# A change to a kernel

A Trainium2 kernel in raw Bass. Each change is traced through the code before it is run; then its result is given, and at the end why.

## The inputs

From the reference program:

~~~python
kernel_name = 'mk_macaron_d1_jaxref_r8_3f3598'
~~~

The reference program's inputs, by name, type and shape:

~~~text
L0_attn_x: float32 [2, 1024, 128]
L0_attn_q_w1: float32 [128, 128]
L0_attn_q_b1: float32 [128]
L0_attn_q_w2: float32 [128, 128]
L0_attn_q_b2: float32 [128]
L0_attn_k_w1: float32 [128, 128]
L0_attn_k_b1: float32 [128]
L0_attn_k_w2: float32 [128, 128]
L0_attn_k_b2: float32 [128]
L0_attn_v_w: float32 [128, 128]
L0_attn_v_b: float32 [128]
L0_attn_g_w: float32 [128, 128]
L0_attn_g_b: float32 [128]
L0_attn_p_w: float32 [128, 128]
L0_attn_p_b: float32 [128]
L0_ffn_cn_w1: float32 [128, 128]
L0_ffn_cn_b1: float32 [128]
L0_ffn_cn_w2: float32 [128, 64]
L0_ffn_cn_b2: float32 [64]
L0_ffn_cn_w3: float32 [64, 32]
L0_ffn_cn_b3: float32 [32]
L0_ffn_cn_w4: float32 [32, 1]
L0_ffn_cn_b4: float32 [1]
L0_ffn_gc_w1: float32 [128, 64]
L0_ffn_gc_b1: float32 [64]
L0_ffn_gc_w2: float32 [64, 32]
L0_ffn_gc_b2: float32 [32]
L0_ffn_gc_w3: float32 [32, 1]
L0_ffn_gc_b3: float32 [1]
L0_ffn_adaptive_range: float32 [1]
~~~

## The kernel

This version passes the check below. Parts that the changes do not touch are left out, as marked.

~~~python
import concourse.bass as bass
import concourse.mybir as mybir
from concourse.alu_op_type import AluOpType as ALU
from contextlib import ExitStack
B, N, D, H = 2, 1024, 128, 16
HD = D // H
SLOTS = B * N // D
T = N // SLOTS
GROUPS, GS = 4, SLOTS // 4
GW = GS * D
CYCLES = 3
ITEMS = CYCLES * GROUPS
SCALE = HD ** -0.5
EPS = 1e-5
EXP_TOP = 2.0 ** 60
BASE_COUPLING = 0.1
EARLY = dict(ident=(0, 128), w1=(128, 256), w1t=(256, 384), vec=(384, 400), sel=(400, 402))
NET = dict(w2=(0, 64), w3=(64, 128), w4=(128, 132), gc1=(132, 196), gc2=(196, 228), gc3=(228, 229))
ATT = dict(q1=(0, 128), k1=(128, 256), v=(256, 384), g=(384, 512), q2=(512, 640), k2=(640, 768),
           p=(768, 896), mask=(896, 1024), ones=(1024, 1152))
C1, C2, PROD, SUM, AB2, TURN2, BASE, DIR, PART, AB3 = 0, 1, 2, 3, 4, 6, 8, 10, 12, 14
VEC = dict(b1=0, b2=1, b3=2, q1=3, k1=4, v=5, b4=6, gc1=7, gc2=8, gc3=9, range=10)
ROWS = dict(g=0, q2=1, k2=2, p=3)
def width(table):
    return max(end for _, end in table.values())
def build(nc, x, early, net, att, rows, out):
    f32, bf16 = mybir.dt.float32, mybir.dt.bfloat16
    ACT = mybir.ActivationFunctionType
    scratch = nc.dram_tensor("x_mid_scratch", (B * N, D), f32).ap()
    with ExitStack() as ctx:
        def sb(name, shape, dt=f32):
            return ctx.enter_context(nc.sbuf_tensor(name, shape, dt))
        def sem(name):
            return ctx.enter_context(nc.semaphore(name))
# ... lines 35 to 38 left out
        def E(name):
            return early_sb[:, EARLY[name][0]:EARLY[name][1]]
        def W(name, parts=128):
            return net_sb[0:parts, NET[name][0]:NET[name][1]]
        def A(name):
            return att_sb[:, ATT[name][0]:ATT[name][1]]
        def vec(name, parts=128):
            at = EARLY["vec"][0] + VEC[name]
            return early_sb[0:parts, at:at + 1]
        ident = E("ident")
# ... lines 49 to 59 left out
        x_in = sb("x_in", [128, SLOTS, D])
# ... lines 61 to 63 left out
        ln = sb("ln", [128, SLOTS, D])
# ... lines 65 to 72 left out
        small = sb("small", [128, 3 * GROUPS, 4, GS])
# ... lines 74 to 76 left out
        tf = sb("tf", [128, 2 * ITEMS, GS])
        coef = sb("coef", [128, 2, 16, GROUPS, GS])
# ... lines 79 to 82 left out
        h1k = sb("h1k", [128, B, SLOTS, T])
        vT = sb("vT", [128, B, SLOTS, T])
        gate = sb("gate", [128, SLOTS, D])
        qk = sb("qk", [128, 8, GS, D])
        am = sb("am", [128, B, D])
        ai = sb("ai", [128, B, D])
        zr = sb("zr", [128, B, D])
        zi = sb("zi", [128, B, D])
        mix = sb("mix", [128, B, D])
        og = sb("og", [128, H, SLOTS, HD])
        ogT = sb("ogT", [128, H, D])
        bank = [ctx.enter_context(nc.psum_tensor(f"bank{i}", [128, 512], f32)) for i in range(8)]
        trans_ps = bank[0:2]
# ... lines 96 to 98 left out
        x_loaded = [sem(f"x_loaded{g}") for g in range(GROUPS)]
        early_loaded, net_loaded, att_loaded, rows_loaded = (
            sem(n) for n in ("early_loaded", "net_loaded", "att_loaded", "rows_loaded"))
        x_mid_stored, x_att_loaded, out_stored = (sem(n) for n in ("x_mid_stored", "x_att_loaded", "out_stored"))
        ones_ready, consts_ready, signs_ready, bias_rows_ready, pool_step, dve_step = (
            sem(n) for n in ("ones_ready", "consts_ready", "signs_ready", "bias_rows_ready", "pool_step", "dve_step"))
        alpha_ready, terms_ready, straight_ready = (sem(n) for n in ("alpha_ready", "terms_ready", "straight_ready"))
        stats_ready, moments_ready, rstd_ready, ln_ready, tln_ready = (
            sem(n) for n in ("stats_ready", "moments_ready", "rstd_ready", "ln_ready", "tln_ready"))
        trans_done, trans_read, pq_done, pq_read = (
            sem(n) for n in ("trans_done", "trans_read", "pq_done", "pq_read"))
        coupling_ready, rot_ready, finish_coef_ready, twisted_ready = (
            sem(n) for n in ("coupling_ready", "rot_ready", "finish_coef_ready", "twisted_ready"))
        pre_ready, l2_done, gelu2_done, l3_done, gelu3_done, l4_done, tanh_done = (
            sem(n) for n in ("pre_ready", "l2_done", "gelu2_done", "l3_done", "gelu3_done", "l4_done", "tanh_done"))
        gf_pe, gf_act, x_mid_ready, x_out_ready = (sem(n) for n in ("gf_pe", "gf_act", "x_mid_ready", "x_out_ready"))
        proj1_done, proj1_read, qk_done, exp_done, clamp_done, log_done, soft_done = (
            sem(n) for n in ("proj1_done", "proj1_read", "qk_done", "exp_done", "clamp_done", "log_done",
                             "soft_done"))
        a_done, am_ready, zsum_done, mix_ready, mixed_done, og_ready, proj_done, x_att_ready = (
            sem(n) for n in ("a_done", "am_ready", "zsum_done", "mix_ready", "mixed_done", "og_ready",
                             "proj_done", "x_att_ready"))
        def use_ln(f, g):
            return 24 * f + (0, 1, 3, 5)[g]
        def use_pre(f, s):
            return 24 * f + ((2, 4, 6, 7)[s] if s < GROUPS else GROUPS + s)
        def use_ln_att(g):
            return 16 + g
        def use_og(hg):
            return 20 + hg
        LN_SRC = [x_in, x_mid, x_att]
        def group(t, g):
            return t[:, GS * g:GS * g + GS]
        block = ctx.enter_context(nc.Block())
        @block.sync
        def _(sp):
            x_v = x.rearrange("(p s) f -> p s f", p=128)
            for g in range(GROUPS):
                sp.dma_start(group(x_in, g), x_v[:, GS * g:GS * g + GS, :]).then_inc(x_loaded[g], 16)
            sp.dma_start(rows_sb[:, :], rows).then_inc(rows_loaded, 16)
            sp.dma_start(att_sb[:, :], att).then_inc(att_loaded, 16)
# ... lines 140 to 155 left out
        def _(pool):
            steps = [0]
            def then(ins):
                steps[0] += 1
                ins.then_inc(pool_step, 1)
                pool.wait_ge(pool_step, steps[0])
            def rstd(n):
                mv, o = moments[:, n], small[:, n]
                pool.wait_ge(moments_ready, n + 1)
                nc.gpsimd.tensor_scalar(o[:, 0], mv[:, :, 0], -1.0, 0.0, ALU.mult, ALU.add)
                then(nc.gpsimd.tensor_scalar(o[:, 1], mv[:, :, 1], 1.0, EPS, ALU.mult, ALU.add))
                then(nc.gpsimd.tensor_tensor(o[:, 2], o[:, 1], minus_half[:, :], ALU.pow))
                nc.gpsimd.tensor_tensor(o[:, 3], o[:, 2], o[:, 0], ALU.mult).then_inc(rstd_ready, 1)
            def rotate(f, g):
                pool.wait_ge(coupling_ready, 2 * GROUPS * f + g + 1)
                for j in range(GS):
                    at = GS * g + j
                    last = nc.gpsimd.tensor_scalar(rot[:, at], pq[:, at, 0], coef[:, f, C1, g, j:j + 1],
                                                   -1.0, ALU.mult, ALU.mult)
                then(last)
                nc.gpsimd.tensor_tensor(group(rot, g), group(rot, g), group(pq, g)[:, :, 1],
                                        ALU.add).then_inc(rot_ready, 1)
            def finish_terms(f):
                def rows(first, count=1):
                    return coef[:, f, first:first + count].rearrange("p r g j -> p r (g j)")
                pool.wait_ge(coupling_ready, 2 * GROUPS * (f + 1))
                pool.wait_ge(alpha_ready, f + 1)
                nc.gpsimd.tensor_tensor(rows(PROD), rows(C1), rows(C2), ALU.mult)
                then(nc.gpsimd.tensor_tensor(rows(SUM), rows(C1), rows(C2), ALU.add))
                for row, src, by, plus in ((AB2, PROD, -0.5, 0.5), (AB2 + 1, SUM, 0.5, 0.0),
                                           (TURN2, SUM, -0.5, 0.0), (TURN2 + 1, PROD, -0.5, 0.5)):
                    last = nc.gpsimd.tensor_scalar(rows(row), rows(src), by, plus, ALU.mult, ALU.add)
                then(last)
                nc.gpsimd.tensor_scalar(rows(DIR, 2), rows(TURN2, 2), range_03, 0.0, ALU.mult, ALU.add)
                then(nc.gpsimd.tensor_scalar(rows(BASE, 2), rows(TURN2, 2), alpha[:, f:f + 1], 0.0,
                                             ALU.mult, ALU.add))
                nc.gpsimd.tensor_tensor(rows(BASE, 2), rows(BASE, 2), rows(AB2, 2),
                                        ALU.add).then_inc(terms_ready, 1)
            def scale_twisted(f, g):
                pool.wait_ge(tln_ready, GROUPS * f + g + 1)
                pool.wait_ge(finish_coef_ready, GROUPS * f + g + 1)
                for j in range(GS):
                    t = tln[:, GS * g + j]
                    last = nc.gpsimd.tensor_scalar(t, t, coef[:, f, AB3 + 1, g, j:j + 1], 0.0,
                                                   ALU.mult, ALU.add)
                last.then_inc(twisted_ready, 1)
# ... lines 202 to 204 left out
            for g in range(GROUPS):
                rstd(g)
            pool.wait_ge(rows_loaded, 16)
            pool.wait_ge(early_loaded, 16)
            then(nc.gpsimd.tensor_copy(row_hi[:, :], rows_sb[:, :]))
            then(nc.gpsimd.tensor_tensor(row_rest[:, :], rows_sb[:, :], row_hi[:, :], ALU.subtract))
# ... lines 211 to 215 left out
            then(nc.gpsimd.tensor_scalar(row_part[:, :], row_rest[:, :], ident[0:3, 2:3], 0.0, ALU.mult, ALU.add))
            nc.gpsimd.tensor_tensor(bias_rows[0:3, :], row_pick[:, :], row_part[:, :],
                                    ALU.add).then_inc(bias_rows_ready, 1)
            pool.wait_ge(bias_rows_ready, 1)
            for g in range(GROUPS):
                rotate(0, g)
            finish_terms(0)
            scale_twisted(0, 0)
            for g in range(GROUPS):
                if g + 1 < GROUPS:
                    scale_twisted(0, g + 1)
                rstd(GROUPS + g)
            for g in range(GROUPS):
                rstd(2 * GROUPS + g)
            for g in range(GROUPS):
                rotate(1, g)
            finish_terms(1)
            for g in range(GROUPS):
                scale_twisted(1, g)
        @block.scalar
        def _(act):
            act.dma_start(early_sb[:, :], early).then_inc(early_loaded, 16)
            act.dma_start(net_sb[:, :], net).then_inc(net_loaded, 16)
            nc.scalar.preload_act_table_set("gelu_and_others")
            def take_transposed(use, dst, func=ACT.Identity, bias=0.0):
                act.wait_ge(trans_done, use + 1)
                nc.scalar.activation(dst, trans_ps[use % 2][:, :], func, bias=bias).then_inc(trans_read, 1)
            def gelu1(f, s):
                n = ITEMS * f + s
                if n >= 2:
                    act.wait_ge(l2_done, n - 1)
                take_transposed(use_pre(f, s), h1[:, n % 2], ACT.Gelu, vec("b1"))
            def gelu2(f, s):
                n = ITEMS * f + s
                act.wait_ge(l2_done, n + 1)
                if n >= 2:
                    act.wait_ge(l3_done, n - 1)
                nc.scalar.activation(h2[:, n % 2], l2_ps[:, 0:GW // 2], ACT.Gelu,
                                     bias=vec("b2")).then_inc(gelu2_done, 1)
            def gelu3(f, s):
                n = ITEMS * f + s
                act.wait_ge(l3_done, n + 1)
                if n >= 2:
                    act.wait_ge(l4_done, n - 1)
                nc.scalar.activation(h3[:, n % 2], l3_ps[:, 0:GW // 4], ACT.Gelu,
                                     bias=vec("b3")).then_inc(gelu3_done, 1)
            def tanh(f, s):
                n = ITEMS * f + s
                act.wait_ge(l4_done, n + 1)
                nc.scalar.activation(tf[:, n], l4_ps[:, 0:GS], ACT.Tanh, bias=half_b4, scale=0.5
                                     ).then_inc(tanh_done, 1)
            def take_ln(f, g):
                act.wait_ge(trans_done, use_ln(f, g) + 1)
                for b in range(B):
                    src = trans_ps[use_ln(f, g) % 2][:, :].rearrange("p (s b t) -> p b s t", s=GS, b=B)[:, b]
                    dst = lnT[:, GW * g:GW * g + GW].rearrange("p (s b t) -> p b s t", s=GS, b=B)[:, b]
                    last = nc.scalar.activation(dst, src, ACT.Identity, accum_out=token_sum[:, f, g, b:b + 1])
                last.then_inc(trans_read, 1)
            def normalise(n):
                act.wait_ge(rstd_ready, n + 1)
                layer, g = divmod(n, GROUPS)
                act.wait_ge((x_mid_ready, x_att_ready)[layer - 1], g + 1)
                for j in range(GS):
                    last = nc.scalar.activation(ln[:, GS * g + j], LN_SRC[layer][:, GS * g + j], ACT.Identity,
                                                scale=small[:, n, 2, j:j + 1], bias=small[:, n, 3, j:j + 1])
                last.then_inc(ln_ready, 1)
            def twist(f, g):
                src = group(ln, g).rearrange("p s (q e) -> p s q e", q=4)
                dst = group(tln, g).rearrange("p s (q e) -> p s q e", q=4)
                nc.scalar.activation(dst[:, :, 0:4:3], src[:, :, 2:0:-1], ACT.Identity)
                nc.scalar.activation(dst[:, :, 1:3], src[:, :, 3::-3], ACT.Identity,
                                     scale=-1.0).then_inc(tln_ready, 1)
            def context_step(f, k):
                act.wait_ge(gf_pe, 3 * f + k + 1)
                if k == 0:
                    ins = nc.scalar.activation(gf[0:64, f, 2:4], gf_ps[0:64, 8:10], ACT.Gelu, bias=vec("gc1", 64),
                                               scale=1.0 / N)
                elif k == 1:
                    wide = gf_ps[0:32, 16:18].unsqueeze(2).to_broadcast([32, B, T])
                    ins = nc.scalar.activation(g2x[:, f, :].rearrange("p (b t) -> p b t", b=B), wide, ACT.Gelu,
                                               bias=vec("gc2", 32))
                else:
                    ins = nc.scalar.activation(gf[:, f, 6:7], gf_ps[:, 24:25], ACT.Tanh, bias=half_gb3, scale=0.5)
                ins.then_inc(gf_act, 1)
            def ffn(f):
                for g in range(2):
                    if f:
                        normalise(2 * GROUPS + g)
                for g in range(2):
                    take_ln(f, g)
                for k in range(GROUPS):
                    if k >= 1:
                        gelu2(f, k - 1)
                    gelu1(f, k)
                    if k >= 2:
                        tanh(f, k - 2)
                    if k >= 1:
                        gelu3(f, k - 1)
                    if k == 2:
                        context_step(f, 1)
                    if k + 2 < GROUPS:
                        if f:
                            normalise(2 * GROUPS + k + 2)
                        take_ln(f, k + 2)
                    if k in (1, 2):
                        context_step(f, 2 * k - 2)
                gelu1(f, GROUPS)
                for k in range(GROUPS, ITEMS + 2):
                    if k < ITEMS + 1:
                        gelu2(f, k - 1)
                    tanh(f, k - 2)
                    if k + 1 < ITEMS:
                        gelu1(f, k + 1)
                    if k < ITEMS + 1:
                        gelu3(f, k - 1)
                    if GROUPS <= k < 2 * GROUPS:
                        twist(f, k - GROUPS)
            act.wait_ge(early_loaded, 16)
            for dst, src, by in ((half_b4, "b4", 0.5), (half_gb3, "gc3", 0.5), (range_07, "range", 0.7),
                                 (range_03, "range", 0.3)):
                ins = nc.scalar.activation(dst, vec(src), ACT.Identity, scale=by)
            ins.then_inc(consts_ready, 1)
            for p in (0, 96):
# ... lines 339 to 343 left out
            def take_proj1(g, i):
                dst, bias = ((h1q, vec("q1")), (h1k, vec("k1")), (vT, vec("v")), (gate, 0.0))[i]
                act.wait_ge(proj1_done, 4 * g + i + 1)
                if i == 3:
                    d, src = group(dst, g).rearrange("p s e -> p (s e)"), bank[2 + i][:, :]
                else:
                    d = dst[:, :, GS * g:GS * g + GS, :].rearrange("p b s t -> p s b t")
                    src = bank[2 + i][:, :].rearrange("p (s b t) -> p s b t", s=GS, b=B)
                nc.scalar.activation(d, src, ACT.Gelu, bias=bias).then_inc(proj1_read, 1)
# ... lines 353 to 378 left out
        def _(dve):
            steps = [0]
            def then(ins):
                steps[0] += 1
                ins.then_inc(dve_step, 1)
                dve.wait_ge(dve_step, steps[0])
            def bn_stats(n):
                layer, g = divmod(n, GROUPS)
                if layer == 0:
                    dve.wait_ge(x_loaded[g], 16)
                else:
                    dve.wait_ge((x_mid_ready, x_att_ready)[layer - 1], g + 1)
                for j in range(GS):
                    last = nc.vector.bn_stats(stats[:, n, j], LN_SRC[layer][:, GS * g + j])
                last.then_inc(stats_ready, 1)
                dve.wait_ge(stats_ready, n + 1)
                for j in range(GS):
                    last = nc.vector.bn_aggr(moments[:, n, j], stats[:, n, j])
                last.then_inc(moments_ready, 1)
            def normalise(g):
                dve.wait_ge(rstd_ready, g + 1)
                for j in range(GS):
                    last = nc.vector.tensor_scalar(ln[:, GS * g + j], x_in[:, GS * g + j],
                                                   small[:, g, 2, j:j + 1], small[:, g, 3, j:j + 1],
                                                   ALU.mult, ALU.add)
                last.then_inc(ln_ready, 1)
            def take_pq(f, g):
                for half in range(2):
                    dve.wait_ge(pq_done, 2 * (GROUPS * f + g) + half + 1)
                    at = GS * g + 2 * half
                    nc.vector.tensor_copy(pq[:, at:at + 2].rearrange("p s k e -> p (s k e)"),
                                          pq_ps[half][:, :]).then_inc(pq_read, 1)
            def update(f, s):
                cycle, g = divmod(s, GROUPS)
                dve.wait_ge(tanh_done, ITEMS * f + s - GROUPS + 1)
                nc.vector.tensor_scalar(coef[:, f, C1 + cycle - 1, g], tf[:, ITEMS * f + s - GROUPS], range_03,
                                        alpha[:, f:f + 1], ALU.mult, ALU.add).then_inc(coupling_ready, 1)
                dve.wait_ge(coupling_ready, 2 * GROUPS * f + s - GROUPS + 1)
                if cycle == 2:
                    dve.wait_ge(rot_ready, GROUPS * f + g + 1)
                for j in range(GS):
                    at = GS * g + j
                    if cycle == 1:
                        turn, base = pq[:, at, 1], pq[:, at, 0]
                    else:
                        turn, base = rot[:, at], pre[:, at]
                    nc.vector.scalar_tensor_tensor(
                        pre[:, at], turn, coef[:, f, C1 + cycle - 1, g, j:j + 1], base,
                        ALU.mult, ALU.add).then_inc(pre_ready, 1)
            def finish_coef(f, g):
                dve.wait_ge(tanh_done, ITEMS * f + 2 * GROUPS + g + 1)
                dve.wait_ge(terms_ready, f + 1)
                t = tf[:, ITEMS * f + 2 * GROUPS + g].unsqueeze(1).to_broadcast([128, 2, GS])
                then(nc.vector.tensor_tensor(coef[:, f, PART:PART + 2, g], coef[:, f, DIR:DIR + 2, g], t,
                                             ALU.mult))
                nc.vector.tensor_tensor(coef[:, f, AB3:AB3 + 2, g], coef[:, f, PART:PART + 2, g],
                                        coef[:, f, BASE:BASE + 2, g], ALU.add).then_inc(finish_coef_ready, 1)
            def finish_straight(f, g):
                src, dst = ((x_in, x_mid), (x_att, x_out))[f]
                dve.wait_ge(finish_coef_ready, GROUPS * f + g + 1)
                for j in range(GS):
                    at = GS * g + j
                    last = nc.vector.scalar_tensor_tensor(
                        dst[:, at], ln[:, at], coef[:, f, AB3, g, j:j + 1], src[:, at], ALU.mult, ALU.add)
                last.then_inc(straight_ready, 1)
            def finish_twisted(f, g):
                dst = (x_mid, x_out)[f]
                dve.wait_ge(straight_ready, GROUPS * f + g + 1)
                dve.wait_ge(twisted_ready, GROUPS * f + g + 1)
                nc.vector.tensor_tensor(group(dst, g), group(dst, g), group(tln, g),
                                        ALU.add).then_inc((x_mid_ready, x_out_ready)[f], 1)
            def ffn_cycles(f):
                dve.wait_ge(consts_ready, 1)
                dve.wait_ge(gf_act, 3 * f + 3)
                nc.vector.tensor_scalar(alpha[:, f:f + 1], gf[:, f, 6:7], range_07, BASE_COUPLING,
                                        ALU.mult, ALU.add).then_inc(alpha_ready, 1)
                dve.wait_ge(alpha_ready, f + 1)
                for s in range(GROUPS, ITEMS):
                    update(f, s)
                finish_coef(f, 0)
                finish_straight(f, 0)
                for g in range(GROUPS):
                    if g + 1 < GROUPS:
                        finish_coef(f, g + 1)
                        finish_straight(f, g + 1)
                    finish_twisted(f, g)
                    if f == 0:
                        bn_stats(GROUPS + g)
            bn_stats(0)
            bn_stats(1)
            for g in range(GROUPS):
                normalise(g)
                if g + 2 < GROUPS:
                    bn_stats(g + 2)
                if g == 2:
                    take_pq(0, 0)
            for g in range(1, GROUPS):
                take_pq(0, g)
            ffn_cycles(0)
            def mix_first(b):
                dve.wait_ge(a_done, b + 1)
                nc.vector.tensor_tensor(am[:, b], bank[6 + b][:, 0:D], A("mask"), ALU.mult).then_inc(am_ready, 1)
            def mix_second(b):
                dve.wait_ge(zsum_done, b + 1)
                nc.vector.tensor_scalar(zr[:, b], bank[6 + b][:, D:2 * D], float(D), None, ALU.add)
                dve.wait_ge(am_ready, b + 1)
                then(nc.vector.tensor_tensor(ai[:, b], am[:, b], ident, ALU.add))
                then(nc.vector.reciprocal(zi[:, b], zr[:, b]))
                nc.vector.tensor_tensor(mix[:, b], ai[:, b], zi[:, b], ALU.mult).then_inc(mix_ready, 1)
            dve.wait_ge(att_loaded, 16)
            for n in range(8 + 3):
                if n >= 3:
                    dve.wait_ge(log_done, n - 2)
                    e = qk[:, n - 3].rearrange("p s e -> p (s e)")
                    nc.vector.tensor_tensor(e, e, soft_ps[(n - 3) % 6][:, :], ALU.max).then_inc(soft_done, 1)
                if n < 8:
                    dve.wait_ge(exp_done, n + 1)
                    e = qk[:, n].rearrange("p s e -> p (s e)")
                    nc.vector.tensor_scalar(e, e, EXP_TOP, None, ALU.min).then_inc(clamp_done, 1)
                if n == 8:
                    mix_first(0)
# ... lines 500 to 503 left out
            for g in range(GROUPS):
                dve.wait_ge(mixed_done, g + 1)
                nc.vector.tensor_tensor(og[:, :, GS * g:GS * g + GS, :].rearrange("p h j n -> p j h n"),
                                        bank[2 + g][:, :].rearrange("p (j h n) -> p j h n", j=GS, h=H),
                                        group(gate, g).rearrange("p j (h n) -> p j h n", h=H),
                                        ALU.mult).then_inc(og_ready, 1)
            dve.wait_ge(x_att_loaded, 16 * B)
            for hg in range(GROUPS):
                dve.wait_ge(proj_done, hg + 1)
                r = group(x_att, hg).rearrange("p h e -> p (h e)")
                nc.vector.tensor_tensor(r, bank[2 + hg][:, :], r, ALU.add).then_inc(x_att_ready, 1)
                bn_stats(2 * GROUPS + hg)
            for g in range(GROUPS):
                take_pq(1, g)
            ffn_cycles(1)
        @block.tensor
        def _(pe):
            def keep_warm(free_bank, times):
                for _ in range(times):
                    nc.tensor.matmul(free_bank[:, 0:128], ones_bf[:, :], ones_bf[:, :], start=True, stop=True)
            def transpose_group(use, tiles, first_ready=None):
                if use >= 2:
                    pe.wait_ge(trans_read, use - 1)
                for j, tile in enumerate(tiles):
                    if first_ready is not None:
                        pe.wait_ge(pre_ready, first_ready + j)
                    last = nc.tensor.transpose(trans_ps[use % 2][:, D * j:D * j + D], tile, ident)
                last.then_inc(trans_done, 1)
            def transpose_ln(layer, g, use):
                pe.wait_ge(ln_ready, GROUPS * layer + g + 1)
                transpose_group(use, [ln[:, GS * g + j] for j in range(GS)])
            def products_pq(f, g):
                pe.wait_ge(trans_read, use_ln(f, g) + 1)
                for half in range(2):
                    if f or g:
                        pe.wait_ge(pq_read, 2 * (GROUPS * f + g) + half - 1)
                    for j in range(2):
                        at = D * (GS * g + 2 * half + j)
                        last = nc.tensor.matmul(pq_ps[half][:, 2 * D * j:2 * D * (j + 1)], lnT[:, at:at + D],
                                                early_sb[:, EARLY["w1"][0]:EARLY["w1t"][1]],
                                                start=True, stop=True)
                    last.then_inc(pq_done, 1)
            def transpose_pre(f, s):
                cycle, g = divmod(s, GROUPS)
                if cycle == 0:
                    pe.wait_ge(pq_read, 2 * (GROUPS * f + g) + 2)
                    tiles = [pq[:, GS * g + j, 0] for j in range(GS)]
                    transpose_group(use_pre(f, s), tiles)
                else:
                    tiles = [pre[:, GS * g + j] for j in range(GS)]
                    transpose_group(use_pre(f, s), tiles, first_ready=GS * (2 * GROUPS * f + s - GROUPS) + 1)
            def layer2(f, s):
                n = ITEMS * f + s
                pe.wait_ge(trans_read, use_pre(f, s) + 1)
                if n:
                    pe.wait_ge(gelu2_done, n)
                if n == ITEMS:
                    pe.wait_ge(x_att_ready, 3)
                for half in range(2):
                    last = nc.tensor.matmul(l2_ps[64 * half:64 * half + 64, 0:GW // 2], W("w2"),
                                            h1[:, n % 2, GW // 2 * half:GW // 2 * (half + 1)],
                                            start=True, stop=True)
                last.then_inc(l2_done, 1)
            def layer3(f, s):
                n = ITEMS * f + s
                pe.wait_ge(gelu2_done, n + 1)
                if n:
                    pe.wait_ge(gelu3_done, n)
                if n == ITEMS:
                    pe.wait_ge(x_att_ready, 4)
                for half in range(2):
                    last = nc.tensor.matmul(l3_ps[64 * half:64 * half + 64, 0:D], W("w3"),
                                            h2[:, n % 2, D * half:D * half + D], start=True, stop=True)
                last.then_inc(l3_done, 1)
            def layer4(f, s):
                n = ITEMS * f + s
                pe.wait_ge(gelu3_done, n + 1)
                if n:
                    pe.wait_ge(tanh_done, n)
                nc.tensor.matmul(l4_ps[:, 0:GS], h3[:, n % 2], W("w4"), start=True, stop=True).then_inc(l4_done, 1)
            def context_step(f, k):
                if k == 0:
                    pe.wait_ge(trans_read, use_ln(f, GROUPS - 1) + 1)
                    for g in range(GROUPS):
                        ins = nc.tensor.matmul(gf_ps[0:64, 8:10], W("gc1"), token_sum[:, f, g],
                                               start=(g == 0), stop=(g == GROUPS - 1))
                else:
                    pe.wait_ge(gf_act, 3 * f + k)
                    if k == 1:
                        ins = nc.tensor.matmul(gf_ps[0:32, 16:18], W("gc2", 64), gf[0:64, f, 2:4],
                                               start=True, stop=True)
                    else:
                        ins = nc.tensor.matmul(gf_ps[:, 24:25], g2x[:, f], W("gc3", 32), start=True, stop=True)
                ins.then_inc(gf_pe, 1)
            def ffn(f):
                transpose_ln(2 * f, 0, use_ln(f, 0))
                transpose_ln(2 * f, 1, use_ln(f, 1))
                products_pq(f, 0)
                for k in range(GROUPS):
                    transpose_pre(f, k)
                    if k >= 2:
                        layer4(f, k - 2)
                    if k >= 1:
                        layer3(f, k - 1)
                    if k == 2:
                        context_step(f, 1)
                    if k + 2 < GROUPS:
                        transpose_ln(2 * f, k + 2, use_ln(f, k + 2))
                    if k + 1 < GROUPS:
                        products_pq(f, k + 1)
                    if k in (1, 2):
                        context_step(f, 2 * k - 2)
                    layer2(f, k)
                transpose_pre(f, GROUPS)
                for k in range(GROUPS, ITEMS + 2):
                    if k + 1 < ITEMS:
                        transpose_pre(f, k + 1)
                    layer4(f, k - 2)
                    if k < ITEMS + 1:
                        layer3(f, k - 1)
                    if k < ITEMS:
                        layer2(f, k)
            def biased(dst, row, tiles, weights):
                bias = bias_rows[:, D * ROWS[row]:D * ROWS[row] + D].unsqueeze(1).to_broadcast([128, GS, D])
                nc.tensor.matmul(dst[:, :].rearrange("p (j e) -> p j e", j=GS), ones_bf[:, :], bias,
                                 start=True, stop=False, skip_group_check=True)
                for j, tile in enumerate(tiles):
                    last = nc.tensor.matmul(dst[:, D * j:D * j + D], tile, weights, start=False,
                                            stop=(j == GS - 1), skip_group_check=True)
                return last
# ... lines 634 to 638 left out
            ffn(0)
            pe.wait_ge(gelu2_done, ITEMS)
            pe.wait_ge(gelu3_done, ITEMS)
            pe.wait_ge(att_loaded, 16)
            pe.wait_ge(bias_rows_ready, 1)
            transpose_ln(1, 0, use_ln_att(0))
            for g in range(GROUPS):
                pe.wait_ge(trans_read, use_ln_att(g) + 1)
                for i, name in enumerate(("q1", "k1", "v")):
                    if g:
                        pe.wait_ge(proj1_read, 4 * (g - 1) + i + 1)
                    nc.tensor.matmul(bank[2 + i][:, :], A(name), lnT[:, GW * g:GW * g + GW],
                                     start=True, stop=True).then_inc(proj1_done, 1)
                if g + 1 < GROUPS:
                    transpose_ln(1, g + 1, use_ln_att(g + 1))
# ... lines 654 to 657 left out
            def softplus_inputs(i):
                b, u = divmod(i, 2)
                for x_, (h, row) in enumerate(((h1q, "q2"), (h1k, "k2"))):
                    n = 2 * i + x_
                    if i == 2:
                        pe.wait_ge(trans_read, use_ln_att(GROUPS - 1) + 1)
                    elif i < 2:
                        pe.wait_ge(proj1_read, 4 * (GROUPS - 1) + n + 1)
                    else:
                        pe.wait_ge(soft_done, n - 5)
                    tiles = [h[:, b, 8 * u + 2 * j:8 * u + 2 * j + 2, :].rearrange("p s t -> p (s t)")
                             for j in range(GS)]
                    biased(soft_ps[n % 6], row, tiles, A(row)).then_inc(qk_done, 1)
            def product_qk(i):
                b, u = divmod(i, 2)
                pe.wait_ge(soft_done, 2 * i + 2)
                if i == 0:
                    pe.wait_ge(tanh_done, ITEMS)
                for j in range(GS):
                    last = nc.tensor.matmul(bank[6 + b][:, 0:D], qk[:, 2 * i + 1, j], qk[:, 2 * i, j],
                                            start=(u == 0 and j == 0), stop=(u == 1 and j == GS - 1))
                if u == 1:
                    last.then_inc(a_done, 1)
            def z_sum(b):
                pe.wait_ge(am_ready, b + 1)
                nc.tensor.matmul(bank[6 + b][:, D:2 * D], A("ones"), am[:, b], start=True,
                                 stop=True).then_inc(zsum_done, 1)
            softplus_inputs(0)
            softplus_inputs(1)
            softplus_inputs(2)
            product_qk(0)
            softplus_inputs(3)
            product_qk(1)
            z_sum(0)
            product_qk(2)
            product_qk(3)
            z_sum(1)
            for g in range(GROUPS):
                pe.wait_ge(soft_done, 8)
                pe.wait_ge(mix_ready, B)
                for j in range(GS):
                    for b in range(B):
                        last = nc.tensor.matmul(bank[2 + g][T * b:T * b + T, D * j:D * j + D],
                                                vT[:, b, GS * g + j, :], mix[:, b], start=True, stop=True)
                last.then_inc(mixed_done, 1)
            pe.wait_ge(og_ready, GROUPS)
            def transpose_og(hg):
                transpose_group(use_og(hg), [og[:, GS * hg + j].rearrange("p j n -> p (j n)") for j in range(GS)])
            transpose_og(0)
            for hg in range(GROUPS):
                if hg + 1 < GROUPS:
                    transpose_og(hg + 1)
                pe.wait_ge(trans_read, use_og(hg) + 1)
                biased(bank[2 + hg], "p", [ogT[:, GS * hg + j] for j in range(GS)], A("p")).then_inc(proj_done, 1)
            pe.wait_ge(x_att_ready, 2)
            ffn(1)
def kernel(**inputs):
# ... lines 715 to 722 left out
    def put(dst, table, name, value, row=0, col=0):
        c = table[name][0] + col
        dst[row:row + value.shape[0], c:c + value.shape[1]] = value
# ... lines 726 to 735 left out
    for name, (value, times) in columns.items():
        v = np.tile(value, times)
# ... lines 738 to 749 left out
    rows = np.tile(np.concatenate([a["attn_g_b"], a["attn_q_b2"], a["attn_k_b2"], a["attn_p_b"]])[None], (3, 1))
# ... lines 751 to 753 left out
    args = [nc.dram_tensor(f"in_{k}", v.shape, mb.dt.from_np(v.dtype), kind="ExternalInput").ap()
            for k, v in arrays.items()]
    out = nc.dram_tensor("out_x", (B * N, D), mb.dt.float32, kind="ExternalOutput").ap()
# ... lines 757 to 760 left out
~~~

## The check

Each version is built for the chip and then run in the instruction-level simulator with its race detector on. The run must end, and the outputs must be finite and agree with the reference within bounds. A version can fail by a data race, a semaphore race, a deadlock, NaN or inf, wrong values, a read of memory that it has not written, or a refusal by the build. The simulator fills memory that was never written with NaN and refuses most reads of bytes that still belong to an earlier tile.

## Change 1, to the kernel above

~~~diff
--- before.py
+++ after.py
@@ -86,7 +86,6 @@
         qk = sb("qk", [128, 8, GS, D])
         am = sb("am", [128, B, D])
         ai = sb("ai", [128, B, D])
-        zr = sb("zr", [128, B, D])
         zi = sb("zi", [128, B, D])
         mix = sb("mix", [128, B, D])
         og = sb("og", [128, H, SLOTS, HD])
@@ -102,7 +101,9 @@
         x_mid_stored, x_att_loaded, out_stored = (sem(n) for n in ("x_mid_stored", "x_att_loaded", "out_stored"))
         ones_ready, consts_ready, signs_ready, bias_rows_ready, pool_step, dve_step = (
             sem(n) for n in ("ones_ready", "consts_ready", "signs_ready", "bias_rows_ready", "pool_step", "dve_step"))
-        alpha_ready, terms_ready, straight_ready = (sem(n) for n in ("alpha_ready", "terms_ready", "straight_ready"))
+        alpha_ready, terms_ready, straight_ready, ln_first_ready = (
+            sem(n) for n in ("alpha_ready", "terms_ready", "straight_ready", "ln_first_ready"))
+        part_ready = sem("part_ready")
         stats_ready, moments_ready, rstd_ready, ln_ready, tln_ready = (
             sem(n) for n in ("stats_ready", "moments_ready", "rstd_ready", "ln_ready", "tln_ready"))
         trans_done, trans_read, pq_done, pq_read = (
@@ -119,9 +120,9 @@
             sem(n) for n in ("a_done", "am_ready", "zsum_done", "mix_ready", "mixed_done", "og_ready",
                              "proj_done", "x_att_ready"))
         def use_ln(f, g):
-            return 24 * f + (0, 1, 3, 5)[g]
+            return 24 * f + (0, 1, 2, 4)[g]
         def use_pre(f, s):
-            return 24 * f + ((2, 4, 6, 7)[s] if s < GROUPS else GROUPS + s)
+            return 24 * f + ((3, 5, 6, 7)[s] if s < GROUPS else GROUPS + s)
         def use_ln_att(g):
             return 16 + g
         def use_og(hg):
@@ -175,10 +176,10 @@
                 then(last)
                 nc.gpsimd.tensor_tensor(group(rot, g), group(rot, g), group(pq, g)[:, :, 1],
                                         ALU.add).then_inc(rot_ready, 1)
-            def finish_terms(f):
+            def finish_terms(f, h):
                 def rows(first, count=1):
-                    return coef[:, f, first:first + count].rearrange("p r g j -> p r (g j)")
-                pool.wait_ge(coupling_ready, 2 * GROUPS * (f + 1))
+                    return coef[:, f, first:first + count, 2 * h:2 * h + 2].rearrange("p r g j -> p r (g j)")
+                pool.wait_ge(coupling_ready, 2 * GROUPS * f + GROUPS + 2 * h + 2)
                 pool.wait_ge(alpha_ready, f + 1)
                 nc.gpsimd.tensor_tensor(rows(PROD), rows(C1), rows(C2), ALU.mult)
                 then(nc.gpsimd.tensor_tensor(rows(SUM), rows(C1), rows(C2), ALU.add))
@@ -219,7 +220,8 @@
             pool.wait_ge(bias_rows_ready, 1)
             for g in range(GROUPS):
                 rotate(0, g)
-            finish_terms(0)
+            finish_terms(0, 0)
+            finish_terms(0, 1)
             scale_twisted(0, 0)
             for g in range(GROUPS):
                 if g + 1 < GROUPS:
@@ -229,7 +231,8 @@
                 rstd(2 * GROUPS + g)
             for g in range(GROUPS):
                 rotate(1, g)
-            finish_terms(1)
+            finish_terms(1, 0)
+            finish_terms(1, 1)
             for g in range(GROUPS):
                 scale_twisted(1, g)
         @block.scalar
@@ -275,10 +278,10 @@
                 act.wait_ge(rstd_ready, n + 1)
                 layer, g = divmod(n, GROUPS)
                 act.wait_ge((x_mid_ready, x_att_ready)[layer - 1], g + 1)
-                for j in range(GS):
+                for j in range(GS // 2):
                     last = nc.scalar.activation(ln[:, GS * g + j], LN_SRC[layer][:, GS * g + j], ACT.Identity,
                                                 scale=small[:, n, 2, j:j + 1], bias=small[:, n, 3, j:j + 1])
-                last.then_inc(ln_ready, 1)
+                last.then_inc(ln_first_ready, 1)
             def twist(f, g):
                 src = group(ln, g).rearrange("p s (q e) -> p s q e", q=4)
                 dst = group(tln, g).rearrange("p s (q e) -> p s q e", q=4)
@@ -298,14 +301,18 @@
                     ins = nc.scalar.activation(gf[:, f, 6:7], gf_ps[:, 24:25], ACT.Tanh, bias=half_gb3, scale=0.5)
                 ins.then_inc(gf_act, 1)
             def ffn(f):
-                for g in range(2):
-                    if f:
-                        normalise(2 * GROUPS + g)
-                for g in range(2):
-                    take_ln(f, g)
+                if f:
+                    normalise(2 * GROUPS)
+                    normalise(2 * GROUPS + 1)
+                take_ln(f, 0)
+                take_ln(f, 1)
                 for k in range(GROUPS):
                     if k >= 1:
                         gelu2(f, k - 1)
+                    if k + 2 < GROUPS:
+                        if f:
+                            normalise(2 * GROUPS + k + 2)
+                        take_ln(f, k + 2)
                     gelu1(f, k)
                     if k >= 2:
                         tanh(f, k - 2)
@@ -313,23 +320,18 @@
                         gelu3(f, k - 1)
                     if k == 2:
                         context_step(f, 1)
-                    if k + 2 < GROUPS:
-                        if f:
-                            normalise(2 * GROUPS + k + 2)
-                        take_ln(f, k + 2)
                     if k in (1, 2):
                         context_step(f, 2 * k - 2)
+                    twist(f, k)
                 gelu1(f, GROUPS)
                 for k in range(GROUPS, ITEMS + 2):
+                    tanh(f, k - 2)
                     if k < ITEMS + 1:
                         gelu2(f, k - 1)
-                    tanh(f, k - 2)
                     if k + 1 < ITEMS:
                         gelu1(f, k + 1)
                     if k < ITEMS + 1:
                         gelu3(f, k - 1)
-                    if GROUPS <= k < 2 * GROUPS:
-                        twist(f, k - GROUPS)
             act.wait_ge(early_loaded, 16)
             for dst, src, by in ((half_b4, "b4", 0.5), (half_gb3, "gc3", 0.5), (range_07, "range", 0.7),
                                  (range_03, "range", 0.3)):
@@ -391,15 +393,17 @@
                 for j in range(GS):
                     last = nc.vector.bn_stats(stats[:, n, j], LN_SRC[layer][:, GS * g + j])
                 last.then_inc(stats_ready, 1)
+            def bn_moments(n):
                 dve.wait_ge(stats_ready, n + 1)
                 for j in range(GS):
                     last = nc.vector.bn_aggr(moments[:, n, j], stats[:, n, j])
                 last.then_inc(moments_ready, 1)
-            def normalise(g):
-                dve.wait_ge(rstd_ready, g + 1)
-                for j in range(GS):
-                    last = nc.vector.tensor_scalar(ln[:, GS * g + j], x_in[:, GS * g + j],
-                                                   small[:, g, 2, j:j + 1], small[:, g, 3, j:j + 1],
+            def normalise(n):
+                dve.wait_ge(rstd_ready, n + 1)
+                layer, g = divmod(n, GROUPS)
+                for j in range(GS // 2 if layer else 0, GS):
+                    last = nc.vector.tensor_scalar(ln[:, GS * g + j], LN_SRC[layer][:, GS * g + j],
+                                                   small[:, n, 2, j:j + 1], small[:, n, 3, j:j + 1],
                                                    ALU.mult, ALU.add)
                 last.then_inc(ln_ready, 1)
             def take_pq(f, g):
@@ -425,12 +429,14 @@
                     nc.vector.scalar_tensor_tensor(
                         pre[:, at], turn, coef[:, f, C1 + cycle - 1, g, j:j + 1], base,
                         ALU.mult, ALU.add).then_inc(pre_ready, 1)
+            def finish_part(f, g):
+                dve.wait_ge(tanh_done, ITEMS * f + 2 * GROUPS + g + 1)
+                dve.wait_ge(terms_ready, 2 * f + g // 2 + 1)
+                t = tf[:, ITEMS * f + 2 * GROUPS + g].unsqueeze(1).to_broadcast([128, 2, GS])
+                nc.vector.tensor_tensor(coef[:, f, PART:PART + 2, g], coef[:, f, DIR:DIR + 2, g], t,
+                                        ALU.mult).then_inc(part_ready, 1)
             def finish_coef(f, g):
-                dve.wait_ge(tanh_done, ITEMS * f + 2 * GROUPS + g + 1)
-                dve.wait_ge(terms_ready, f + 1)
-                t = tf[:, ITEMS * f + 2 * GROUPS + g].unsqueeze(1).to_broadcast([128, 2, GS])
-                then(nc.vector.tensor_tensor(coef[:, f, PART:PART + 2, g], coef[:, f, DIR:DIR + 2, g], t,
-                                             ALU.mult))
+                dve.wait_ge(part_ready, GROUPS * f + g + 1)
                 nc.vector.tensor_tensor(coef[:, f, AB3:AB3 + 2, g], coef[:, f, PART:PART + 2, g],
                                         coef[:, f, BASE:BASE + 2, g], ALU.add).then_inc(finish_coef_ready, 1)
             def finish_straight(f, g):
@@ -455,21 +461,38 @@
                 dve.wait_ge(alpha_ready, f + 1)
                 for s in range(GROUPS, ITEMS):
                     update(f, s)
+                finish_part(f, 0)
                 finish_coef(f, 0)
                 finish_straight(f, 0)
+                finish_part(f, 1)
+                finish_coef(f, 1)
                 for g in range(GROUPS):
                     if g + 1 < GROUPS:
-                        finish_coef(f, g + 1)
                         finish_straight(f, g + 1)
                     finish_twisted(f, g)
+                    if g + 2 < GROUPS and f:
+                        finish_part(f, g + 2)
+                        finish_coef(f, g + 2)
                     if f == 0:
+                        if g + 2 < GROUPS:
+                            finish_part(f, g + 2)
                         bn_stats(GROUPS + g)
+                        if g + 2 < GROUPS:
+                            finish_coef(f, g + 2)
+                        bn_moments(GROUPS + g)
+                        if g >= 1:
+                            normalise(GROUPS + g - 1)
+                if f == 0:
+                    normalise(2 * GROUPS - 1)
             bn_stats(0)
+            bn_moments(0)
             bn_stats(1)
+            bn_moments(1)
             for g in range(GROUPS):
                 normalise(g)
                 if g + 2 < GROUPS:
                     bn_stats(g + 2)
+                    bn_moments(g + 2)
                 if g == 2:
                     take_pq(0, 0)
             for g in range(1, GROUPS):
@@ -478,12 +501,11 @@
             def mix_first(b):
                 dve.wait_ge(a_done, b + 1)
                 nc.vector.tensor_tensor(am[:, b], bank[6 + b][:, 0:D], A("mask"), ALU.mult).then_inc(am_ready, 1)
+                dve.wait_ge(am_ready, b + 1)
+                nc.vector.tensor_tensor(ai[:, b], am[:, b], ident, ALU.add)
             def mix_second(b):
                 dve.wait_ge(zsum_done, b + 1)
-                nc.vector.tensor_scalar(zr[:, b], bank[6 + b][:, D:2 * D], float(D), None, ALU.add)
-                dve.wait_ge(am_ready, b + 1)
-                then(nc.vector.tensor_tensor(ai[:, b], am[:, b], ident, ALU.add))
-                then(nc.vector.reciprocal(zi[:, b], zr[:, b]))
+                then(nc.vector.reciprocal(zi[:, b], bank[6 + b][:, D:2 * D]))
                 nc.vector.tensor_tensor(mix[:, b], ai[:, b], zi[:, b], ALU.mult).then_inc(mix_ready, 1)
             dve.wait_ge(att_loaded, 16)
             for n in range(8 + 3):
@@ -513,7 +535,12 @@
                 r = group(x_att, hg).rearrange("p h e -> p (h e)")
                 nc.vector.tensor_tensor(r, bank[2 + hg][:, :], r, ALU.add).then_inc(x_att_ready, 1)
                 bn_stats(2 * GROUPS + hg)
-            for g in range(GROUPS):
+                bn_moments(2 * GROUPS + hg)
+                if hg >= 1:
+                    normalise(2 * GROUPS + hg - 1)
+            take_pq(1, 0)
+            normalise(3 * GROUPS - 1)
+            for g in range(1, GROUPS):
                 take_pq(1, g)
             ffn_cycles(1)
         @block.tensor
@@ -531,6 +558,8 @@
                 last.then_inc(trans_done, 1)
             def transpose_ln(layer, g, use):
                 pe.wait_ge(ln_ready, GROUPS * layer + g + 1)
+                if layer:
+                    pe.wait_ge(ln_first_ready, GROUPS * (layer - 1) + g + 1)
                 transpose_group(use, [ln[:, GS * g + j] for j in range(GS)])
             def products_pq(f, g):
                 pe.wait_ge(trans_read, use_ln(f, g) + 1)
@@ -600,6 +629,8 @@
                 transpose_ln(2 * f, 1, use_ln(f, 1))
                 products_pq(f, 0)
                 for k in range(GROUPS):
+                    if k + 2 < GROUPS:
+                        transpose_ln(2 * f, k + 2, use_ln(f, k + 2))
                     transpose_pre(f, k)
                     if k >= 2:
                         layer4(f, k - 2)
@@ -607,8 +638,6 @@
                         layer3(f, k - 1)
                     if k == 2:
                         context_step(f, 1)
-                    if k + 2 < GROUPS:
-                        transpose_ln(2 * f, k + 2, use_ln(f, k + 2))
                     if k + 1 < GROUPS:
                         products_pq(f, k + 1)
                     if k in (1, 2):
@@ -616,9 +645,9 @@
                     layer2(f, k)
                 transpose_pre(f, GROUPS)
                 for k in range(GROUPS, ITEMS + 2):
+                    layer4(f, k - 2)
                     if k + 1 < ITEMS:
                         transpose_pre(f, k + 1)
-                    layer4(f, k - 2)
                     if k < ITEMS + 1:
                         layer3(f, k - 1)
                     if k < ITEMS:
@@ -679,9 +708,18 @@
                 if u == 1:
                     last.then_inc(a_done, 1)
             def z_sum(b):
+                z = bank[6 + b][:, D:2 * D]
+                nc.tensor.matmul(z, A("ones"), A("ones"), start=True, stop=False)
                 pe.wait_ge(am_ready, b + 1)
-                nc.tensor.matmul(bank[6 + b][:, D:2 * D], A("ones"), am[:, b], start=True,
-                                 stop=True).then_inc(zsum_done, 1)
+                nc.tensor.matmul(z, A("ones"), am[:, b], start=False, stop=True).then_inc(zsum_done, 1)
+            def mix_values(b):
+                pe.wait_ge(mix_ready, b + 1)
+                for g in range(GROUPS):
+                    for j in range(GS):
+                        last = nc.tensor.matmul(bank[2 + g][T * b:T * b + T, D * j:D * j + D],
+                                                vT[:, b, GS * g + j, :], mix[:, b], start=True, stop=True)
+                    if b == B - 1:
+                        last.then_inc(mixed_done, 1)
             softplus_inputs(0)
             softplus_inputs(1)
             softplus_inputs(2)
@@ -691,15 +729,10 @@
             z_sum(0)
             product_qk(2)
             product_qk(3)
+            pe.wait_ge(soft_done, 8)
+            mix_values(0)
             z_sum(1)
-            for g in range(GROUPS):
-                pe.wait_ge(soft_done, 8)
-                pe.wait_ge(mix_ready, B)
-                for j in range(GS):
-                    for b in range(B):
-                        last = nc.tensor.matmul(bank[2 + g][T * b:T * b + T, D * j:D * j + D],
-                                                vT[:, b, GS * g + j, :], mix[:, b], start=True, stop=True)
-                last.then_inc(mixed_done, 1)
+            mix_values(1)
             pe.wait_ge(og_ready, GROUPS)
             def transpose_og(hg):
                 transpose_group(use_og(hg), [og[:, GS * hg + j].rearrange("p j n -> p (j n)") for j in range(GS)])
~~~

### Trace

1. The hunks in order.
   - `zr` is dropped.
   - `ln_first_ready` and `part_ready` are added.
   - `use_ln` becomes (0,1,2,4) and `use_pre` (3,5,6,7).
   - `finish_terms(f, h)` works on group pairs of `coef`.
   - ACT `normalise` writes only slots 0 and 1 of each `ln` group and increments `ln_first_ready`.
   - ACT `ffn`: `take_ln`, `twist` and `tanh` move.
   - `bn_moments` is split from `bn_stats`. DVE `normalise(n)` now serves all layers.
   - `finish_part` is split from `finish_coef`, and the DVE loops are reordered.
   - `mix_first` computes `ai`. `mix_second` takes the reciprocal straight from PSUM.
   - PE: `transpose_ln` waits on both `ln` semaphores and moves earlier, and `layer4` moves.
   - PE `z_sum` gains a ones-by-ones matmul. `mix_values` replaces the value loop.

2. Do the transposer indices match both queues? PE issues ln0 (0), ln1 (1), ln2 (2), pre0 (3), ln3 (4), pre1 (5), pre2 (6), pre3 (7), then pre4 at 8. ACT takes ln0, ln1, then ln2 and gelu1(0) at k=0, ln3 and gelu1(1) at k=1, then gelu1(2), gelu1(3), gelu1(4). Both orders are 0 to 8. `pe.wait_ge(trans_read, use - 1)` protects the bank used two before. For f=1 the base is 24, following 16 to 23.

3. Can the earlier `transpose_ln` deadlock? For f=0 at k=0, use 2 wants `ln_ready` 3. DVE runs `normalise(2)` before `take_pq(0, 0)`, and `products_pq(0,0)` precedes on PE. At k=1, use 4 wants `ln_ready` 4. DVE reaches `normalise(3)` after `take_pq(0,0)`, whose `pq_done` 2 is already issued. For f=1, `ln_ready` 9, 10 and 11 come at hg=1, 2 and 3, and 12 comes after `take_pq(1, 0)`. That needs only uses 24 and 25. ACT `normalise(10)` needs `x_att_ready` 3 and `rstd_ready` 11, both reached from the hg loop. No cycle appears.

4. The split of `ln`: ACT writes slots 0 and 1, DVE slots 2 and 3 (`range(GS // 2 if layer else 0, GS)`). `transpose_ln` waits `ln_ready` 4·layer+g+1 and `ln_first_ready` 4(layer-1)+g+1, so group 0 of layer 2 wants 9 and 5, matching the increments. Overwrite of old `ln`: DVE `normalise(4)` follows `finish_twisted(0,0)`, which waited `twisted_ready`, which followed `tln_ready` from ACT's read. ACT's half waits `x_mid_ready`, after `straight_ready`. Ordered.

5. Does `twist(f,k)` read complete data? `take_ln(f,k)` comes earlier on ACT and waits for `trans_done`, which follows both `ln` semaphores. It writes `tln` for f=1 long after `finish_twisted(0,k)` read it, since ACT waited for `x_mid_ready` during layer 1. `tln_ready` still counts 4f+k+1.

6. `finish_terms`: `coupling_ready` 8f+4+2h+2 is 6 and 8 for f=0, that is, C2 of groups 0-1 and 2-3. The slice `2 * h:2 * h + 2` merges to 8 contiguous values. `terms_ready` rises 1, 2, 3, 4, and the waits `2 * f + g // 2 + 1` are 1, 1, 2, 2, 3, 3, 4, 4. `part_ready` is raised in order 0 to 3 per f, and each `finish_coef` waits on its own count.

7. DVE against Pool in the first finish: g=1 reaches `normalise(4)` wanting `rstd_ready` 5. Pool needs only `scale_twisted(0,1)` (`finish_coef_ready` 2) and moments 5, both given. At g=3, `normalise(6)` wants 7; Pool does `scale_twisted(0,3)` with `finish_coef_ready` 4, given at g=1. `normalise(7)` wants 8, after moments 8. Closed.

8. Does the PE/ACT reorder in the long loop cycle? At k=4 PE `layer4(2)` wants `gelu3_done` 3, made in ACT k=3. ACT `gelu1(4)` wants transpose 8, issued before that. ACT `tanh(2)` then wants `l4_done` 3. At k=5 `layer4(3)` wants gelu3(3), whose inputs PE issued at k=4. It advances.

9. `mix_values(0)` now precedes `z_sum(1)`. It wants `mix_ready` 1, from `mix_second(0)`, which wants `zsum_done` 1, already issued. The calls of `mix_second` are partly left out: kernel. With `mix_second(0)` first, nothing there needs `zsum_done` 2. `mixed_done` rises only at b=1, once per g, after both halves of each bank. Each matmul has `start=True`, so clearing bits loses no sum.

10. `ai` has no increment, but `mix` reads it after `then(reciprocal)`, a later instruction of the same FIFO with a completed wait between. The reciprocal has one PSUM input, which is legal on VectorE.

11. `z_sum` values: ones times ones gives 128 = D if the table is all ones (its fill is left out: kernel). The second matmul has `start=False`, so it adds onto bits set by the first. Its `start=True` clears the bits of bank 6+b, but the A group there has stopped.

12. The wait that moved in `z_sum`: formerly `pe.wait_ge(am_ready, b + 1)` preceded any z matmul. Now `nc.tensor.matmul(z, A("ones"), A("ones"), start=True, stop=False)` comes before it. Who uses that bank at that time? `product_qk(1)` raises `a_done` 1. DVE `mix_first(0)` waits for it and reads `bank[6 + b][:, 0:D]`, that is bank 6, columns 0-127, all 128 partitions. PE goes straight on to write bank 6, columns 128-255, all 128 partitions. Is anything ordering them? `am_ready` 1 is raised by that read and waited for only after the new write. The write raises nothing that `mix_first` waits for. So they are unordered. For b=1, `product_qk(3)` raises `a_done` 2, then PE waits only `soft_done` 8 and `mix_ready` 1 before the same write in bank 7. Neither implies `mix_first(1)` has run.

13. Do disjoint columns save it? The Trainium skill's PSUM page states that a TensorE write and a VectorE access in the same bank and quadrant collide even at disjoint columns, and that guarding must go by bank and quadrant. All four quadrants are shared. The old placement of the wait was the guard. Are there similar pairs in the old code? `gf_ps` and `l4_ps` might share a bank, but their definitions are left out: kernel. That leaves some doubt about how strictly the detector treats banks.

14. Weighing: semaphore counts, queue order and the `ln` split all close. One fault remains, the first z matmul against `mix_first` in banks 6 and 7, a PSUM bank conflict nothing orders. It is expected to be reported as a race before values matter. A pass would require a detector that looks only at bytes or at actual overlap in time.

Verdict before the run: it fails with a data race (chance of passing: 30 in 100).

### Result

The version failed with a data race.

~~~text
PsumBankConflict: PSUM bank conflict (core 0): DVE READ(bank6) and the earlier PE WRITE(bank6) both use PSUM bank 6, partitions 0-31, and nothing orders them: the earlier instruction is PE instruction #293 and engine DVE is only synchronized with PE instructions through #292.
Prior Instruction I-1762 :  PE Matmult out=[dt.float32@bank6_set+128:[[512, 128], [1, 128]]] in=[dt.float32@att_sb_set+1024:[[1152, 128], [1, 128]], dt.float32@att_sb_set+1024:[[1152, 128], [1, 128]]] start_tensor_calc=True stop_tensor_calc=False tile_size=(128, 128) tile_position=(0, 0) 
Current Instruction I-1065 : DVE TensorTensor wait:S[a_done]>=1 out=[dt.float32@am_set:[[256, 128], [1, 128]]] in=[dt.float32@bank6_set:[[512, 128], [1, 128]], dt.float32@att_sb_set+896:[[1152, 128], [1, 128]]] op=AluOpType.mult  update:S[am_ready]++1
~~~

## Trying a fix

Step 12 found it. PE #293 is the first z matmul of `z_sum(0)`, writing bank 6 from column 128; I-1065 is the read in `mix_first(0)`. The `am_ready` wait must precede both z matmuls, which also guards bank 7 in `z_sum(1)`.

~~~diff
--- before.py
+++ after.py
@@ -710,6 +710,6 @@
             def z_sum(b):
                 z = bank[6 + b][:, D:2 * D]
+                pe.wait_ge(am_ready, b + 1)
                 nc.tensor.matmul(z, A("ones"), A("ones"), start=True, stop=False)
-                pe.wait_ge(am_ready, b + 1)
                 nc.tensor.matmul(z, A("ones"), am[:, b], start=False, stop=True).then_inc(zsum_done, 1)
             def mix_values(b):
~~~

`am_ready` b+1 is raised by the bank read itself, so both z matmuls now follow it. No count changes, and `mix_first` needs only `a_done`, so no new cycle arises. The constant D still comes from the ones-by-ones product, likely correct although the table fill is left out. The remaining risk is a fault hidden later, in `mix_values`, the unmarked `ai` write or the second `ffn`; their orders close on a recount. Chance of passing: 87 in 100.

The patched version passed the check.

The run confirms that the moved `am_ready` wait removes the reported conflict, with no deadlock, race or wrong value behind it; the patched version was not run on a chip. It cures the fault in both calls of `z_sum`. It gives up the part of the change that issued the ones product before the wait, but D is still added in PSUM. That the `ones` table holds ones was guessed from a left-out fill.

## Why change 1 failed

The message supplies the rule: a PE write and a DVE read of one PSUM bank and the same partitions need an order between them, disjoint columns or not. The Trainium skill's PSUM page agrees: a TensorE write and a VectorE access in one bank and quadrant collide even at disjoint columns, with error 1004 and possibly wrong read data. In the first kernel the `am_ready` wait stood before the only z matmul. A chip would be exposed whenever the two overlap (not run).

The trace in hindsight. Steps 12 and 13 decided it, and they hold for bank 6. Step 5's "both `ln` semaphores" holds only for f=1: at f=0 `transpose_ln` waits for `ln_ready` alone, which there covers all four slots.

The bank 7 half of step 12, "Neither implies `mix_first(1)` has run", rested on left-out lines: they hold the order of `mix_first(1)` and `mix_second(0)` on DVE, and the message shows bank 6 alone. In the patched version that order no longer matters to the z write, since `z_sum(1)` waits for `am_ready` 2 before it. Steps 4 and 5 lean on ACT's layer 1 `normalise` calls, and step 11 on the fill of `ones`; both are left out.

The doubt in steps 13 and 14, whether the detector counts by bank or by bytes, is settled: by bank and partitions.

To carry over. When a matmul is hoisted above a wait, check which engine may still read or write any columns of that PSUM bank and quadrant, and whether the removed order was what held the matmul's write back. A write placed after the increment that releases the other engine is not covered by it.
